# A change to a kernel

A Trainium2 kernel in raw Bass. Each change is traced through the code before it is run; then its result is given, and at the end why.

## The inputs

The reference program's inputs, by name, type and shape:

~~~text
L0_attn_a_x: float32 [2, 1024, 512]
L0_attn_a_w_in: float32 [2560, 512]
L0_attn_a_w_out: float32 [512, 512]
L0_attn_b_Wq1: float32 [512, 512]
L0_attn_b_Wq2: float32 [512, 512]
L0_attn_b_Wk: float32 [512, 512]
L0_attn_b_Wv: float32 [512, 512]
L0_attn_b_Wlam: float32 [512, 16]
L0_attn_b_Wo: float32 [512, 512]
L0_ffn_w_gate_up: float32 [4096, 512]
L0_ffn_w_proj: float32 [512, 2048]
~~~

## The kernel

This version passes the check below. Parts that the changes do not touch are left out, as marked.

~~~python
from contextlib import ExitStack
import concourse.bass as bass
from concourse import mybir
F32 = mybir.dt.float32
F32R = mybir.dt.float32r
BF16 = mybir.dt.bfloat16
F16 = mybir.dt.float16
ALU = mybir.AluOpType
ACT = mybir.ActivationFunctionType
AX = mybir.AxisListType
ds = bass.ds
P = 128
D = 512
NB, S = 2, 1024
NT = NB * S
BLK = 512
NBLK = NT // BLK
TPB = BLK // P
# ... lines 19 to 28 left out
UP = 1024.0
class Steps:
    def __init__(self, eng, sem, per=0, before=0, turn=0):
        self.eng, self.sem, self.per, self.before, self.turn, self.k = eng, sem, per, before, turn, 0
    def did(self, ins):
        ins.then_inc(self.sem, 1)
        self.k += 1
        return ins
    def value(self):
        return self.before + self.turn * self.per + self.k
    def settle(self):
        self.eng.wait_ge(self.sem, self.value())
NAMES = ("q", "k", "v", "a", "g")
COL = {n: i * D for i, n in enumerate(NAMES)}
NSTEP = NBLK * KT
NP = 3
PIECES = NSTEP * NP
DEPTH = 3
HPQ = TPB * (P // HD)
NORMS = [("in", 0, -9), ("in", 1, 0), ("in", 2, 1), ("mid", 0, 4), ("in", 3, 5), ("mid", 1, 8), ("mid", 2, 12),
         ("mid", 3, NSTEP)]
NORM_NTH = {(kind, blk): g for g, (kind, blk, _) in enumerate(NORMS)}
STATS_IN = {at: g for g, (_, _, at) in enumerate(NORMS)}
ROOT_IN = {at + 1: g for g, (_, _, at) in enumerate(NORMS)}
TURN_IN = {at + 2: g for g, (_, _, at) in enumerate(NORMS)}
OUT_IN = {KT * (i + 1): i for i in range(NBLK - 1)}
TURN_USES = []
for _s in range(-1, NSTEP):
    if _s in TURN_IN or _s == -1:
        _g = TURN_IN.get(_s, 0)
        TURN_USES += [("norm", _g, t) for t in range(TPB)]
    if _s in OUT_IN:
        TURN_USES += [("out", OUT_IN[_s], t) for t in range(TPB)]
def lows_by(g, t):
    return sum(TPB for n, (kind, _, _) in enumerate(NORMS) if kind == "mid" and n < g) + t + 1
class FeedForward:
    def __init__(self, nc, ctx, tag, core, gate_up, down, mem):
        sem = lambda n: ctx.enter_context(nc.semaphore(f"{tag}_{n}"))
        self.core, self.gu, self.wd, self.hT = core, gate_up, down, core["hT16"]
        self.h, self.hi, self.lo, self.sg, self.sq, self.acc, self.rinv = mem
        self.made_up, self.gated, self.hidden, self.squared, self.sq_added = (
            sem("made_up"), sem("gated"), sem("hidden"), sem("squared"), sem("sq_added"))
        self.summed, self.rooted, self.scaled, self.high, self.low = (
            sem("summed"), sem("rooted"), sem("scaled"), sem("high"), sem("low"))
        self.down, self.added, self.vec = sem("down"), sem("added"), sem("s_vec")
        self.halves_read = sem("halves_read")
# ... lines 75 to 93 stand in the diff
            between(m)
# ... lines 95 to 101 stand in the diff
            pe.wait_ge(self.low, j * MT + m + 1)
            if m == 0:
                if j == NBLK - 1:
                    pe.wait_ge(self.rooted, NBLK)
                    pe.wait_ge(self.hidden, NBLK * MT)
                elif j:
                    pe.wait_ge(self.added, j * TPB)
            for t in range(TPB):
                for half, src in enumerate((self.hi, self.lo)):
                    last = pe.matmul(self.down_bank(j, t), src[:, m * BLK + t * P:m * BLK + (t + 1) * P],
                                     self.wd[:, m * D:(m + 1) * D],
                                     start=(m + half == 0), stop=(m == MT - 1 and half == 1))
                if m == MT - 1:
# ... lines 115 to 121 stand in the diff
        n = i * MT + m
# ... lines 123 to 129 stand in the diff
        if n >= 2:
            act.wait_ge(self.sq_added, n - 1)
        act.activation(self.sq[m % 2], self.h[:, m * BLK:(m + 1) * BLK], ACT.Square).then_inc(self.squared, 1)
    def root(self, act, i):
# ... lines 134 to 140 stand in the diff
        if i and m < MT - 1:
            act.wait_ge(self.halves_read, (i - 1) * (MT - 1) + m + 1)
        elif i:
            act.wait_ge(self.down, i * TPB)
        act.activation(self.hi[:, m * BLK:(m + 1) * BLK], self.h[:, m * BLK:(m + 1) * BLK],
                       ACT.Copy).then_inc(self.high, 1)
    def gates(self, act, i, between=lambda m: None):
        for m in range(MT):
            self.gate(act, i, m)
            if m:
                self.square(act, i, m - 1)
            between(m)
        self.square(act, i, MT - 1)
    def add_square(self, dve, i, m):
        n = i * MT + m
        dve.wait_ge(self.squared, n + 1)
        if m == 0:
            if i:
                dve.wait_ge(self.summed, i)
            dve.tensor_copy(self.acc, self.sq[0]).then_inc(self.sq_added, 1)
        else:
            dve.wait_ge(self.sq_added, n)
# ... lines 163 to 169 stand in the diff
            self.hidden_unit(dve, i, m)
            if m:
                self.add_square(dve, i, m - 1)
            between(m)
        self.add_square(dve, i, MT - 1)
    def invert(self, dve, i):
        dve.wait_ge(self.rooted, i + 1)
        dve.reciprocal(self.rinv, self.rinv).then_inc(self.vec, 1)
        dve.wait_ge(self.vec, i + 1)
    def scale(self, dve, i, m):
        hm = self.h[:, m * BLK:(m + 1) * BLK]
        dve.tensor_tensor(hm, hm, self.rinv, ALU.mult).then_inc(self.scaled, 1)
    def low_half(self, dve, i, m):
        a, b = m * BLK, (m + 1) * BLK
        dve.wait_ge(self.high, i * MT + m + 1)
        dve.tensor_tensor(self.lo[:, a:b], self.h[:, a:b], self.hi[:, a:b], ALU.subtract).then_inc(self.low, 1)
    def halves(self, dve, i):
        self.invert(dve, i)
        for m in range(MT + 1):
            if m < MT:
                self.scale(dve, i, m)
            if m:
                self.low_half(dve, i, m - 1)
    def first_halves_and_second_block(self, dve, between=lambda m: None):
        self.invert(dve, 0)
        for m in range(MT + 1):
            if m < MT:
                self.scale(dve, 0, m)
            if m:
                self.low_half(dve, 0, m - 1)
                dve.wait_ge(self.low, m)
                self.hidden_unit(dve, 1, m - 1)
            if m > 1:
                self.add_square(dve, 1, m - 2)
            if m < MT:
                between(m)
        self.add_square(dve, 1, MT - 1)
    def add(self, dve, j, t):
        xt = self.core["x"][:, (j * TPB + t) * D:(j * TPB + t + 1) * D]
        dve.scalar_tensor_tensor(xt, self.down_bank(j, t), 1.0 / UP, xt, ALU.mult, ALU.add).then_inc(self.added, 1)
    def adds(self, dve, j):
        for t in range(TPB):
            dve.wait_ge(self.down, j * TPB + t + 1)
            self.add(dve, j, t)
LAST = NORM_NTH["mid", NBLK - 1]
FULL = {j: len(NORMS) + j for j in range(NBLK - 1)}
def phase_first(nc, core, x_in, w_inT, w_outT, w_guT, w_pT, wq1, wq2, wk):
    with ExitStack() as ctx:
        sem = lambda n: ctx.enter_context(nc.semaphore("a_" + n))
# ... lines 219 to 231 left out
        ff = FeedForward(nc, ctx, "f1", core, core["W"][:, 0:KT * 2 * HID], core["W"][:, KT * 2 * HID:], (
            win[:, 0:MT * BLK], parts[:, :].bitcast(F16), yo[:, :].bitcast(F16),
            [win[:, (MT + i) * BLK:(MT + i + 1) * BLK] for i in range(2)],
            [win[:, (MT + 2 + i) * BLK:(MT + 3 + i) * BLK] for i in range(2)], q_sb[:, :], qq[:, :]))
# ... lines 236 to 255 left out
        var_ready, root_ready, rows_ready, turned, kept, low_kept = (
            sem("var_ready"), sem("root_ready"), sem("rows_ready"), sem("turned"), sem("kept"), sem("low_kept"))
        vec, gp = sem("s_vec"), sem("s_gp")
        bank, x = core["banks"], core["x"]
# ... lines 260 to 262 left out
        def ring(s, j):
            return bank[(5 * s + j) % 4]
# ... lines 265 to 268 left out
        def turn_bank(g, t):
            at = 4 + t if g >= LAST else 6 + t % 2
            return bank[at].rearrange("p (k t) -> p k t", k=KT)
        def out_bank(i, t):
            return bank[4 + t if i == NBLK - 1 else 6 + t % 2]
# ... lines 274 to 309 left out
        def _(pe):
            def free(use):
                n = TURN_USES.index(use)
                before = [u for u in TURN_USES[:n] if u[2] % 2 == use[2] % 2]
                if before:
# ... lines 315 to 317 left out
                    elif NORMS[g][0] == "in":
                        pe.wait_ge(kept, g * TPB + t + 1)
                    else:
                        pe.wait_ge(low_kept, lows_by(g, t))
            def turn(g, t):
                if g < LAST:
                    free(("norm", g, t))
                elif g == LAST:
# ... lines 326 to 343 left out
            def project(s, j):
                i, c = divmod(s, KT)
                name = NAMES[j]
                if i == 0:
                    if c == 0:
                        pe.wait_ge(w_loaded[name], 16)
                    elif j == 0:
# ... lines 351 to 355 left out
                elif s:
                    if j == 0:
                        pe.wait_ge(dve_took, 2 * s - 1)
                    elif j == 1:
                        pe.wait_ge(act_took, 3 * s - 1)
                    elif j == 2:
# ... lines 362 to 370 left out
            def group(n):
# ... lines 372 to 374 left out
                pe.matmul(bank[5], core["groupones"][:, :], wabs[n % DEPTH], start=True,
                          stop=True).then_inc(group_summed, 1)
            def head_squares(s):
                pe.wait_ge(squared, s + 1)
                if s:
                    pe.wait_ge(q_scaled, s)
                for t in range(TPB):
                    heads = P // HD
                    last = pe.matmul(bank[4][:, t * heads:(t + 1) * heads], qq[:, t * P:(t + 1) * P],
                                     head_cols[:, :], start=True, stop=True)
                last.then_inc(sq_summed, 1)
            def spread(s):
                pe.wait_ge(spread_root, s + 1)
                for t in range(TPB):
                    last = pe.transpose(bank[4][:, t * P:(t + 1) * P], qq[:, t * P:(t + 1) * P], core["ident"][:, :])
                last.then_inc(spread_done, 1)
            pe.wait_ge(ident_ready, 1)
            for t in range(TPB):
                turn(0, t)
            pe.wait_ge(const_ready, 1)
            for s in range(NSTEP):
                project(s, 0)
                group(NP * s)
                project(s, 1)
                head_squares(s)
                project(s, 2)
                group(NP * s + 1)
                if s in OUT_IN:
                    for t in (0, 1):
                        output(OUT_IN[s], t)
                if s in TURN_IN:
                    for t in (0, 1):
                        turn(TURN_IN[s], t)
                project(s, 3)
                spread(s)
                if s in OUT_IN:
                    for t in (2, 3):
                        output(OUT_IN[s], t)
                if s in TURN_IN:
                    for t in (2, 3):
                        turn(TURN_IN[s], t)
                project(s, 4)
                group(NP * s + 2)
            def weights(m):
                if m < 2:
                    pe.wait_ge(dve_took, 2 * NSTEP - 1 + m)
                    pe.wait_ge(act_took, 3 * NSTEP - 1 + m)
                if m % 4 == 0:
                    pe.wait_ge(made, NP * (NSTEP - KT + 2 + m // 8) + m // 4 % 2 + 1)
            def gated_rest(m):
                if 3 <= m < 7:
# ... lines 426 to 431 stand in the diff
                        turn(FULL[j], (m - 7) // 2)
# ... lines 433 to 441 stand in the diff
            ff.up(pe, 2, between=turn_block(0))
            pe.wait_ge(kept, (FULL[0] + 1) * TPB)
            ff.finish(pe, 1, following=2)
            pe.wait_ge(low_kept, 4 * TPB)
            ff.up(pe, 3, between=turn_block(1))
            pe.wait_ge(kept, (FULL[1] + 1) * TPB)
            ff.finish(pe, 2, following=3)
            ff.finish(pe, 3, between=turn_block(2))
        @block.scalar
        def _(act):
            def load(n):
                s, j = divmod(n, NP)
                i, c = divmod(s, KT)
                if j < 2:
                    src = w_guT[i * P:(i + 1) * P, (2 * c + j) * D:(2 * c + j + 1) * D]
                else:
                    src = w_pT[(i * KT + c) * P:(i * KT + c + 1) * P, :]
                act.dma_start(stage[n % 2], src).then_inc(piece_loaded[n % 2], 16)
            def piece(n):
                act.wait_ge(piece_loaded[n % 2], 16 * (n // 2 + 1))
                if n >= DEPTH:
                    act.wait_ge(made, n - DEPTH + 1)
                act.activation(wabs[n % DEPTH], stage[n % 2], ACT.Abs).then_inc(w_abs, 1)
                act.activation(sign[n % DEPTH], stage[n % 2], ACT.Sign).then_inc(w_sign, 1)
                if n + 2 < PIECES:
                    act.wait_ge(w_sign, n + 1)
                    load(n + 2)
            def root(g):
                act.wait_ge(var_ready, g)
                act.activation(dev[g % 2][:, :], var[g % 2][:, :], ACT.Sqrt).then_inc(root_ready, 1)
            def keep(g, t):
                kind, blk = of(g)
                act.wait_ge(turned, g * TPB + t + 1)
                act.activation(half(blk, 0, t) if kind == "mid" else whole(blk, t), turn_bank(g, t),
                               ACT.Copy).then_inc(kept, 1)
            def first_root_of(t):
                act.wait_ge(first_var, t + 1)
                act.activation(dev[0][:, t:t + 1], var[0][:, t:t + 1], ACT.Sqrt).then_inc(first_root, 1)
            for t in range(2):
                first_root_of(t)
                load(t)
            keep(0, 0)
            for t in range(2, TPB):
                first_root_of(t)
                keep(0, t - 1)
            keep(0, TPB - 1)
            act.preload_act_table_set("sigmoid_and_others")
            act.wait_ge(const_ready, 1)
            for s in range(NSTEP):
# ... lines 491 to 510 left out
                act.activation(qq[:, :].rearrange("p (g d) -> p g d", d=HD),
                               inv_q[:, :].unsqueeze(2).to_broadcast([P, HPQ, HD]),
                               ACT.Sqrt).then_inc(spread_root, 1)
# ... lines 514 to 518 left out
                act.activation(ring(s, 3), ring(s, 3), ACT.Sigmoid, bias=core["two"][:, 0:1]).then_inc(sigmoided, 1)
# ... lines 520 to 534 left out
            def keep_block(j):
                def between(m):
# ... lines 537 to 540 left out
                return between
            ff.gates(act, 0, between=gated_rest)
# ... lines 543 to 550 left out
            for i in range(1, NBLK):
# ... lines 552 to 554 left out
                if i + 1 < NBLK:
                    ff.gates(act, i + 1, between=keep_block(i - 1))
# ... lines 557 to 560 left out
        def _(pool):
# ... lines 562 to 565 left out
            pool.memset(core["ones"][:, :], 1.0).then_inc(zeroed, 1)
# ... lines 567 to 585 left out
        def _(dve):
# ... lines 587 to 596 left out
            did(dve.memset(core["eps_up"][:, :], RMS_EPS / (UP * UP)))
# ... lines 598 to 600 left out
            def normal_stats(g):
# ... lines 602 to 611 left out
                did(dve.tensor_scalar(var[b][:, :], mv[b][:, 1:2 * TPB:2], LN_EPS,
                                      1.0 / (UP * UP) if kind == "mid" else 1.0, ALU.add, ALU.mult))
# ... lines 614 to 624 left out
            def keep_low(g, t):
                kind, blk = of(g)
                if kind == "mid":
                    dve.wait_ge(kept, g * TPB + t + 1)
                    dve.tensor_tensor(half(blk, 1, t), turn_bank(g, t), half(blk, 0, t),
                                      ALU.subtract).then_inc(low_kept, 1)
# ... lines 631 to 633 left out
            def quantise(n):
# ... lines 635 to 638 left out
                dve.tensor_scalar(sc[b], bank[5], 1.0 / GROUP, 1e-8, ALU.mult, ALU.max).then_inc(scaled, 1)
# ... lines 640 to 678 left out
            for s in range(NSTEP):
# ... lines 680 to 683 left out
                if g is not None:
# ... lines 685 to 687 left out
                did(dve.tensor_scalar(mean[:, :], bank[4][:, 0:HPQ], 1.0 / HD, RMS_EPS, ALU.mult, ALU.add))
# ... lines 689 to 692 left out
                if g is not None:
# ... lines 694 to 703 left out
                if g is not None:
# ... lines 705 to 717 left out
                dve.tensor_tensor(prefix[:, :], bank[4], q_sb[:, :], ALU.mult).then_inc(q_scaled, 1)
# ... lines 719 to 725 left out
                if g is not None:
# ... lines 727 to 742 left out
            def norm_block(j):
                def between(m):
# ... lines 745 to 750 left out
                return between
            ff.hidden_units(dve, 0, between=gated_rest)
            ff.first_halves_and_second_block(dve)
            for i in range(1, NBLK):
                ff.halves(dve, i)
                ff.adds(dve, i - 1)
                if i + 1 < NBLK:
                    ff.hidden_units(dve, i + 1, between=norm_block(i - 1))
# ... lines 759 to 762 left out
CQ = S // BLK
QT = S // P
HPT = P // HD
# ... lines 766 to 791 left out
    kind, n, last = name[:-1], int(name[-1]), r == TURNS - 1
# ... lines 793 to 810 left out
EPILOGUE = [("den", UNITS - 1, 1)]
EPILOGUE_BANKS = [7]
PLACES = [(u, i, place) for u in range(UNITS) for i in range(NS) for place in range(2)]
PART_AT, ENDING, STEADY = {}, {}, []
for _n, _at in enumerate(PLACES):
    _job = job_from(*_at)
    if _job:
        STEADY.append(_job)
        _parts = PARTS.get(_job[0], 1)
        for _part in range(_parts):
            assert PLACES[_n + _part] not in PART_AT, (_job, PLACES[_n + _part])
            PART_AT[PLACES[_n + _part]] = (_job, _part)
        ENDING[PLACES[_n + _parts - 1]] = _job
JOBS = PROLOGUE + STEADY + EPILOGUE
JOB_BANK = PROLOGUE_BANKS + [7] * len(STEADY) + EPILOGUE_BANKS
NTH = {job: n for n, job in enumerate(JOBS)}
assert len(NTH) == len(JOBS) == len(JOB_BANK)
ON_DVE = [job[0] in ("norm", "neg") for job in JOBS]
FREED_BY_DVE = [sum(ON_DVE[:n + 1]) for n in range(len(JOBS))]
FREED_BY_ACT = [n + 1 - FREED_BY_DVE[n] for n in range(len(JOBS))]
LAST_ON_BANK = [max([m for m in range(n) if JOB_BANK[m] == JOB_BANK[n]], default=None) for n in range(len(JOBS))]
def row_in(u, i):
    n = u * NS + i + LEAD
    return divmod(n, NR) if n < UNITS * NR else None
def out_in(u, i):
    r, w = divmod(u, 2)
    return (r - 1 + w, OUT_AT[w][i]) if i in OUT_AT[w] and 0 < r + w < TURNS else None
OUTS = [(r, two) for r in range(TURNS - 1) for two in range(QT // 2)]
PAIR_USES = [("row", *divmod(n, NR), a) for n in range(LEAD) for a in range(2)]
for _u in range(UNITS):
    for _i in range(NS):
        PAIR_USES += [("score", _u, _i, a) for a in range(2)]
        if row_in(_u, _i):
            PAIR_USES += [("row", *row_in(_u, _i), a) for a in range(2)]
        if out_in(_u, _i):
            PAIR_USES.append(("out", *out_in(_u, _i), 0))
PAIR_NTH = {use: n for n, use in enumerate(PAIR_USES)}
def summed_by(u, s):
    return sum(1 for t in range(NS) if STEPS[t][1]) * u + sum(1 for t in range(s + 1) if STEPS[t][1])
EARLIER_SUMS = summed_by(UNITS - 2, NS - 1)
def first_weights(sp, core, wq1, wq2, wk):
    by_rows = lambda w: w.rearrange("(k p) n -> p k n", p=P)[:, :, 0:P]
    own = lambda i: core["lent"][:, i * BLK:(i + 1) * BLK].rearrange("p (k n) -> p k n", k=KT)
    sp.dma_start(own(0), by_rows(wk)).then_inc(core["lent_loaded"][0], 16)
    for w, src in enumerate((wq1, wq2)):
        for j in range(HPT):
# ... lines 857 to 863 stand in the diff
        sem = lambda n: ctx.enter_context(nc.semaphore("b_" + n))
        sb = lambda n, w, dt=F32: ctx.enter_context(nc.sbuf_tensor("b_" + n, [P, w], dt))
        lent, lent_loaded = core["lent"], core["lent_loaded"]
        early, middle, down = sb("early", 8 * S), sb("middle", 8 * S), sb("down", 4 * S)
        totals, probs, rest = sb("totals", 2 * HPT * BLK), sb("probs", 2 * HPT * BLK), sb("rest", 3 * BLK)
        kT = [[early[:, w * S:(w + 1) * S], middle[:, w * S:(w + 1) * S]] for w in range(2)]
        qT = [[early[:, (2 + w) * S:(3 + w) * S], middle[:, (2 + w) * S:(3 + w) * S]] for w in range(2)]
        v_rows = [early[:, 4 * S:6 * S], middle[:, 4 * S:6 * S]]
        wv_all, spare = early[:, 6 * S:8 * S], [middle[:, 6 * S + i * BLK:6 * S + (i + 1) * BLK] for i in range(4)]
        wk_sl = [lent[:, 0:BLK], spare[0]]
        wq_sl = [[lent[:, (1 + w) * BLK:(2 + w) * BLK], spare[1 + w]] for w in range(2)]
        last_bias = sb("last_bias", BLK)
        bias = [spare[3].bitcast(BF16), last_bias[:, :].bitcast(BF16)]
        yT = [down[:, 0:S], sb("yT1", S)[:, :]]
        lamT = down[:, S:2 * S]
        y_part = [down[:, 2 * S + i * BLK:2 * S + (i + 1) * BLK] for i in range(2)]
        rden = [down[:, 3 * S + i * BLK:3 * S + (i + 1) * BLK] for i in range(2)]
        total = [totals[:, i * HPT * BLK:(i + 1) * HPT * BLK] for i in range(2)]
        prob = [probs[:, i * HPT * BLK:(i + 1) * HPT * BLK] for i in range(2)]
        wo_sl = [sb(f"wo{i}", D) for i in range(2)]
        lam_all = sb("lam_all", KT * HEADS)
        gu, wd = early[:, :].bitcast(BF16), down[:, :].bitcast(BF16)
        ff = FeedForward(nc, ctx, "f2", core, gu, wd, (
            middle[:, :], totals[:, :].bitcast(F16), probs[:, :].bitcast(F16),
            [lent[:, 0:BLK], lent[:, BLK:2 * BLK]], [lent[:, 2 * BLK:3 * BLK], rest[:, 0:BLK]],
            rest[:, BLK:2 * BLK], rest[:, 2 * BLK:3 * BLK]))
        ones_b, select = sb("ones_b", P, BF16), sb("select", QT)
        maxima = [sb(f"maxima{i}", HPT * QT * CQ) for i in range(2)]
        rounded, neg2, negT = sb("rounded", P, BF16), sb("neg2", P), sb("negT", P, BF16)
        after_part = sb("after_part", 2)
        ident_b, later_key, mask = sb("ident_b", P, BF16), sb("later_key", P, BF16), sb("mask", P)
        lam_dram = nc.dram_tensor("lam_rows", [HEADS, NT], F32).ap()
        wk_loaded, wo_loaded = [lent_loaded[0], sem("wk_loaded1")], [sem(f"wo_loaded{i}") for i in range(2)]
        wq_loaded = [[lent_loaded[1 + w], sem(f"wq_loaded{w}1")] for w in range(2)]
        late_added, late_var, late_root, late_ready = (
            sem("late_added"), sem("late_var"), sem("late_root"), sem("late_ready"))
        wv_loaded, lam_loaded = sem("wv_loaded"), sem("lam_loaded")
        lam_kept, lamT_loaded = sem("lam_kept"), sem("lamT_loaded")
        filled, fill_copied, fill_added = sem("filled"), sem("fill_copied"), sem("fill_added")
        row_done, row_max, neg_ready, bias_ready = (
            sem("row_done"), sem("row_max"), sem("neg_ready"), sem("bias_ready"))
        scored, exped, weighed, summed = sem("scored"), sem("exped"), sem("weighed"), sem("summed")
        y_copied, y_ready, inverted, taken = sem("y_copied"), sem("y_ready"), sem("inverted"), sem("taken")
        out_done, out_added = sem("out_done"), sem("out_added")
        shared = sem("shared")
        turn_ready, high_kept = sem("turn_ready"), sem("high_kept")
# ... lines 910 to 924 left out
        bank, x, hT = core["banks"], core["x"], core["hT"]
# ... lines 926 to 932 left out
        def turn_bank(t):
            return bank[TPB + t].rearrange("p (k t) -> p k t", k=KT)
# ... lines 935 to 948 left out
        def _(sp):
# ... lines 950 to 996 left out
            for q in range(4):
                for part in range(2):
                    cols = slice(part * HID + q * D, part * HID + (q + 1) * D)
# ... lines 1000 to 1009 left out
        def _(pe):
            def free(n):
                m = LAST_ON_BANK[n]
                if m is not None:
# ... lines 1014 to 1017 left out
            def project(weights, r, c, k, to):
                at = ((r // HT * CQ + c) * KT + k) * BLK
                return pe.matmul(to, weights[:, k * P:(k + 1) * P], hT[:, at:at + BLK],
                                 start=(k == 0), stop=(k == KT - 1))
            def fill(job, part):
                n, kind = NTH[job], job[0]
                to = bank[JOB_BANK[n]]
                if part == 0:
                    free(n)
                if kind == "k":
                    _, r, c = job
                    if part == 0:
                        pe.wait_ge(wk_loaded[r % 2], 16 * (r // 2 + 1))
                    last = project(wk_sl[r % 2], r, c, part, to)
                elif kind == "q":
                    _, r, w, c = job
                    if part == 0:
                        pe.wait_ge(wq_loaded[w][r % 2], 16 * HPT * (r // 2 + 1))
                    last = project(wq_sl[w][r % 2], r, c, part, to)
                elif kind == "late":
# ... lines 1038 to 1041 left out
                elif kind == "lam":
# ... lines 1043 to 1049 left out
                elif kind == "v":
# ... lines 1051 to 1053 left out
                    t = 2 * two + part // 2
                    for k in (part % 2 * 2, part % 2 * 2 + 1):
# ... lines 1056 to 1059 left out
                elif kind == "den":
                    _, u, c = job
                    pe.wait_ge(summed, summed_by(u, CHUNK_LAST[c]))
                    if u == UNITS - 1:
                        pe.wait_ge(shared, summed_by(u, CHUNK_LAST[c]) - EARLIER_SUMS)
                    for j in range(HPT):
                        rows = slice(HEAD_AT[j] * HD, (HEAD_AT[j] + 1) * HD)
                        last = pe.matmul(to[rows, :], core["ones"][:, 0:HD], heads(total[(u * CQ + c) % 2])[:, j],
                                         start=True, stop=True)
                elif kind == "neg":
# ... lines 1070 to 1077 left out
                if part == PARTS.get(kind, 1) - 1:
                    last.then_inc(filled, 1)
            def fill_all(job):
                for part in range(PARTS.get(job[0], 1)):
                    fill(job, part)
            def take_pair(use):
                n = PAIR_NTH[use]
                if n >= 3:
# ... lines 1086 to 1088 left out
                    elif kind == "out":
# ... lines 1090 to 1124 left out
            def scores(u, s):
# ... lines 1126 to 1137 left out
                for a in range(2):
                    if not diagonal:
                        to.append(take_pair(("score", u, s, a)))
                    for j in (2 * a, 2 * a + 1):
                        rows = slice(j * HD, (j + 1) * HD)
                        pe.matmul(to[a][:, j % 2, off:BLK], ones_b[rows, :],
                                  bias[u % 2][rows, c * BLK + off:(c + 1) * BLK],
# ... lines 1145 to 1150 left out
            def weigh(u, s):
# ... lines 1152 to 1159 left out
                for j in range(HPT):
                    pe.wait_ge(exped, (u * NS + s) * 2 + j // 2 + 1)
                    at = kt * 2 * P + r % 2 * P + (w * 2 + j % 2) * HD
                    last = pe.matmul(bank[6][HEAD_AT[j] * HD:(HEAD_AT[j] + 1) * HD, off:BLK],
# ... lines 1164 to 1176 left out
                    scores(u, i)
                    if u * NS + i:
                        weigh(*divmod(u * NS + i - 1, NS))
                    if i in FILL_BEFORE_ROWS and (u, i, 0) in PART_AT:
                        fill(*PART_AT[u, i, 0])
                    if row_in(u, i):
                        row(*row_in(u, i))
                    if i not in FILL_BEFORE_ROWS and (u, i, 0) in PART_AT:
                        fill(*PART_AT[u, i, 0])
                    if (u, i, 1) in PART_AT:
                        fill(*PART_AT[u, i, 1])
                    if out_in(u, i):
                        output(*out_in(u, i))
            weigh(UNITS - 1, NS - 1)
            def weights(m):
                if m == 0:
                    pe.wait_ge(exped, 2 * NS * UNITS)
                if m % 4 == 0:
                    pe.wait_ge(quarter_loaded[m // 4], 32)
            def tail_output(t):
                if t == 0:
                    pe.wait_ge(wo_loaded[(TURNS - 1) % 2], 16 * ((TURNS - 1) // 2 + 1))
                    pe.wait_ge(y_copied, UNITS * CQ)
                    pe.wait_ge(fill_copied, FREED_BY_ACT[-1])
                    pe.wait_ge(fill_added, FREED_BY_DVE[-1])
                pe.wait_ge(y_ready, CQ * UNITS - 1 + t // TPB)
                if t >= TPB:
                    pe.wait_ge(tail_added, t - TPB + 1)
                pe.matmul(bank[TPB + t % TPB], yT[(TURNS - 1) % 2][:, t * P:(t + 1) * P],
                          wo_sl[(TURNS - 1) % 2][:, :], start=True, stop=True).then_inc(tail_done, 1)
            def tail_turn(blk, t):
                if blk == 1:
                    pe.wait_ge(tail_added, TPB + t + 1)
                elif blk == 2:
                    pe.wait_ge(tail_low, t + 1)
                else:
                    pe.wait_ge(ff.added, t + 1)
                pe.wait_ge(tail_rows, (blk - 1) * TPB + t + 1)
                for k in range(KT):
                    last = pe.transpose(turn_bank(t)[:, k], tail_row(t)[:, k * P:(k + 1) * P], core["ident"][:, :])
                last.then_inc(tail_turned, 1)
            def between(i):
                def hook(m):
                    if i == 0 and m == 0:
                        for job in EPILOGUE:
# ... lines 1222 to 1232 stand in the diff
            pe.wait_ge(down_loaded, 16)
            ff.finish(pe, 0, following=1)
            ff.up(pe, 2, between=between(2))
            pe.wait_ge(tail_low, 3 * TPB)
            ff.finish(pe, 1, following=2)
            ff.up(pe, 3)
            ff.finish(pe, 2, following=3)
            ff.finish(pe, 3)
        @block.scalar
        def _(act):
            def copy_out(job):
                n, kind = NTH[job], job[0]
                src = bank[JOB_BANK[n]]
                if ON_DVE[n]:
                    if kind == "norm":
                        act.wait_ge(filled, n + 1)
                        act.activation(halved(job[1], 0, job[2]), src.rearrange("p (k t) -> p k t", k=KT),
                                       ACT.Copy).then_inc(high_kept, 1)
                    return
                act.wait_ge(filled, n + 1)
                if kind == "k":
                    _, r, c = job
                    half, cols = P // 2, slice(c * BLK, (c + 1) * BLK)
                    for w in range(2):
                        own = slice(w * half, (w + 1) * half)
                        other = slice((1 - w) * half, (2 - w) * half)
                        act.activation(kT[w][r % 2][own, cols], src[own, :], ACT.Copy)
                        last = act.activation(kT[w][r % 2][other, cols], src[own, :], ACT.Copy)
                elif kind == "q":
                    _, r, w, c = job
                    last = act.activation(qT[w][r % 2][:, c * BLK:(c + 1) * BLK], src, ACT.Copy)
                elif kind == "late":
                    at = (NBLK - 1) * KT * BLK
                    last = act.activation(
                        hT[:, at:at + KT * BLK].rearrange("p (k t) -> p k t", k=KT)[:, :, job[1] * P:(job[1] + 1) * P],
                        src.rearrange("p (k t) -> p k t", k=KT), ACT.Copy)
                elif kind == "lam":
                    for j in range(NBLK):
                        own = slice(j * HD, j * HD + HEADS)
                        last = act.activation(yT[0][own, 0:BLK], src[own, :], ACT.Sigmoid)
                elif kind == "v":
                    _, pair, part = job
                    last = act.activation(v_rows[pair % 2][:, part * 4 * P:(part + 1) * 4 * P], src, ACT.Copy)
                elif kind == "den":
                    _, u, c = job
# ... lines 1278 to 1282 left out
            def weigh_out(u, c):
# ... lines 1284 to 1287 left out
                act.activation(y_part[k % 2][:, :], bank[6][:, :], ACT.Copy).then_inc(y_copied, 1)
            def exps(u, s):
# ... lines 1290 to 1294 left out
                elif summed_by(u, s) > 2:
                    act.wait_ge(summed, summed_by(u, s) - 2)
# ... lines 1297 to 1299 left out
                for a in range(2):
                    act.wait_ge(scored, 2 * g + a + 1)
                    act.activation(held(u, s)[:, 2 * a:2 * a + 2, off:BLK], pair_banks(("score", u, s, a))[:, :, off:BLK],
                                   ACT.Exp, scale=SCALE).then_inc(exped, 1)
            copy_out(PROLOGUE[0])
            act.wait_ge(late_var, 1)
            act.activation(l_root[:, :], l_var[:, :], ACT.Sqrt).then_inc(late_root, 1)
            for job in PROLOGUE[1:]:
                copy_out(job)
            for u in range(UNITS):
                for i in range(NS):
# ... lines 1311 to 1315 left out
                    if u == UNITS - 2 and i == 0:
                        act.wait_ge(early_var, 1)
                        act.activation(e_root[:, :], e_var[:, :], ACT.Sqrt).then_inc(early_root, 1)
# ... lines 1319 to 1322 left out
            def between(i):
                def hook(m):
# ... lines 1325 to 1327 left out
                    if i == 0 and m == 14:
                        act.wait_ge(tail_var, 1)
                        act.activation(t_root[:, :], t_var[:, :], ACT.Sqrt).then_inc(tail_root, 1)
                    if m - 1 in TURN_AT.get(i, {}):
                        blk, t = TURN_AT[i][m - 1]
# ... lines 1333 to 1335 left out
            ff.gates(act, 0, between=between(0))
            ff.root(act, 0)
            for m in range(MT):
# ... lines 1339 to 1342 left out
                between(1)(m)
            ff.square(act, 1, MT - 1)
            for i in range(1, NBLK):
# ... lines 1346 to 1348 left out
                if i + 1 < NBLK:
                    ff.gates(act, i + 1, between=between(i + 1))
        @block.gpsimd
        def _(pool):
# ... lines 1353 to 1356 left out
            def spread(u):
                pool.wait_ge(fill_added, FREED_BY_DVE[NTH[("neg", u)]])
                for c in range(CQ):
                    pool.tensor_tensor(
                        bias[u % 2][:, c * BLK:(c + 1) * BLK].rearrange("p (t q) -> p t q", t=TPB),
# ... lines 1362 to 1364 left out
            def add_up(u, s):
# ... lines 1366 to 1370 left out
                if n > 1:
                    pool.wait_ge(summed, n - 1)
                own = slice(0, 2 if u == UNITS - 1 else HPT)
                acc = heads(total[(u * CQ + c) % 2])[:, own, off:BLK]
                pool.tensor_tensor(acc, acc, held(u, s)[:, own, off:BLK], ALU.add).then_inc(summed, 1)
            def take(u, c):
                k, (r, w) = u * CQ + c, divmod(u, 2)
                part, yc = y_part[k % 2][:, :], yT[r % 2][:, c * BLK:(c + 1) * BLK]
# ... lines 1379 to 1382 left out
                if not w:
                    if r >= 2:
                        pool.wait_ge(out_added, OUTS.index((r - 1, 0)))
                    pool.tensor_tensor(yc, part, rden[k % 2][:, :], ALU.mult).then_inc(y_ready, 1)
                else:
# ... lines 1388 to 1390 left out
                    pool.tensor_tensor(part, part, rden[k % 2][:, :], ALU.mult).then_inc(taken, 1)
                    pool.wait_ge(taken, m + 1)
                    pool.tensor_tensor(part, part, lamT[:, c * BLK:(c + 1) * BLK], ALU.mult).then_inc(taken, 1)
                    pool.wait_ge(taken, m + 2)
                    pool.wait_ge(y_ready, k - 1)
                    pool.tensor_tensor(yc, yc, part, ALU.subtract).then_inc(y_ready, 1)
# ... lines 1397 to 1408 left out
        def _(dve):
# ... lines 1410 to 1436 left out
            def share_sum(u, s):
# ... lines 1438 to 1444 left out
                acc = heads(total[(u * CQ + c) % 2])[:, 2:HPT, off:BLK]
                dve.tensor_tensor(acc, acc, held(u, s)[:, 2:HPT, off:BLK], ALU.add).then_inc(shared, 1)
# ... lines 1447 to 1456 left out
            def split(job):
                n, u = NTH[job], job[1]
                src = bank[JOB_BANK[n]][:, 0:P]
                dve.wait_ge(filled, n + 1)
                for part in range(2):
                    v.did(dve.tensor_copy(rounded[:, :], src))
                    v.settle()
                    v.did(dve.scalar_tensor_tensor(src, rounded[:, :], after_part[:, part:part + 1], src,
# ... lines 1465 to 1469 left out
            def finish(job):
# ... lines 1471 to 1474 left out
                src = bank[JOB_BANK[n]]
# ... lines 1476 to 1495 left out
            def early_stats(part):
                if part == 0:
                    dve.wait_ge(out_added, OUTS.index((HT, 0)))
                for t in (2 * part, 2 * part + 1):
                    v.did(dve.bn_stats(e_stats[:, 6 * t:6 * t + 6], x[:, t * D:(t + 1) * D]))
                if part == QT // 2 - 1:
# ... lines 1502 to 1505 left out
                    v.did(dve.tensor_scalar(e_var[:, :], e_mv[:, 1:2 * QT:2], LN_EPS, 1.0 / (UP * UP),
# ... lines 1507 to 1519 left out
            for t in range(TPB):
                xt = x[:, (NT // P - TPB + t) * D:(NT // P - TPB + t + 1) * D]
                dve.scalar_tensor_tensor(xt, bank[t], 1.0 / UP, xt, ALU.mult, ALU.add).then_inc(late_added, 1)
# ... lines 1523 to 1552 left out
                    for place in range(2):
                        if (u, i, place) in ENDING and ON_DVE[NTH[ENDING[u, i, place]]]:
                            finish(ENDING[u, i, place])
                    if out_in(u, i):
                        add_out(*out_in(u, i))
                    if i in INVERT_AT:
                        c, half = INVERT_AT[i]
                        if u >= c:
                            invert(u - c, c, half)
                    if u == UNITS - 3 and i < QT // 2:
                        early_stats(i)
                    if u == UNITS - 1 and STEPS[i][1]:
                        share_sum(u, i)
            dve.wait_ge(out_added, len(OUTS))
            def x_tile(n):
                return x[:, n * D:(n + 1) * D]
            def tail_add(t):
                dve.wait_ge(tail_done, t + 1)
                dve.tensor_tensor(x_tile(QT + t), x_tile(QT + t), bank[TPB + t % TPB], ALU.add).then_inc(tail_added, 1)
            def tail_stats():
                dve.wait_ge(tail_added, QT)
                for t in range(QT):
                    v.did(dve.bn_stats(t_stats[:, 6 * t:6 * t + 6], x_tile(QT + t)))
                v.settle()
                for t in range(QT):
                    v.did(dve.bn_aggr(t_mv[:, 2 * t:2 * t + 2], t_stats[:, 6 * t:6 * t + 6]))
                v.settle()
                dve.tensor_scalar(t_var[:, :], t_mv[:, 1:2 * QT:2], LN_EPS, 1.0 / (UP * UP),
                                  ALU.add, ALU.mult).then_inc(tail_var, 1)
            def tail_norm(blk):
                if blk > 1:
                    dve.wait_ge(tail_turned, (blk - 1) * TPB)
                if blk == 2:
                    dve.wait_ge(tail_root, 1)
                    v.did(dve.reciprocal(t_inv[:, :], t_root[:, :]))
                    v.settle()
                for t in range(TPB):
                    n = blk * TPB + t
                    mv, inv = (e_mv, e_inv) if blk < 2 else (t_mv, t_inv)
                    at = n % QT
                    dve.tensor_scalar(tail_row(t), x_tile(n), mv[:, 2 * at:2 * at + 1], inv[:, at:at + 1],
                                      ALU.subtract, ALU.mult).then_inc(tail_rows, 1)
            def between(i):
                def hook(m):
                    if i == 0 and m == 0:
                        for part in range(2):
# ... lines 1599 to 1605 stand in the diff
                    if m - 1 in TURN_AT.get(i, {}):
                        blk, t = TURN_AT[i][m - 1]
                        dve.wait_ge(tail_high, (blk - 1) * TPB + t + 1)
                        dve.tensor_tensor(halved(blk, 1, t), turn_bank(t), halved(blk, 0, t),
                                          ALU.subtract).then_inc(tail_low, 1)
                return hook
            ff.hidden_units(dve, 0, between=between(0))
            ff.first_halves_and_second_block(dve, between=between(1))
            for i in range(1, NBLK):
                ff.halves(dve, i)
                ff.adds(dve, i - 1)
                if i + 1 < NBLK:
                    ff.hidden_units(dve, i + 1, between=between(i + 1))
            ff.adds(dve, NBLK - 1)
def build(nc, x, w_inT, w_outT, wq1, wq2, wk, wv, wlam, wo, w_guT, w_pT, out):
    nc.disable_value_cache = True
    with ExitStack() as ctx:
        sb = lambda n, w, dt=F32: ctx.enter_context(nc.sbuf_tensor(n, [P, w], dt))
        core = {
            "x": sb("x", NT // P * D), "hT": sb("hT", KT * NT),
            "ident": sb("ident", P), "ones": sb("ones", P),
            "groupones": sb("groupones", P, BF16),
            "two": sb("two", 1), "eps_up": sb("eps_up", 1),
        }
        core["hT16"] = core["hT"][:, :].bitcast(F16)
        core["psum"] = ctx.enter_context(nc.psum_tensor("psum", [P, 8 * BLK], F32))
        core["banks"] = [core["psum"][:, i * BLK:(i + 1) * BLK] for i in range(8)]
        core["norm_banks"] = core["banks"][6:8]
        wide = [P, KT * 2 * HID + MT * D]
        core["W_dram"] = nc.dram_tensor("ternary", wide, BF16).ap()
        lent_width = 3 * BLK
        core["lent"] = sb("lent", lent_width)[:, :]
        core["lent_loaded"] = [ctx.enter_context(nc.semaphore(f"lent_loaded{i}")) for i in range(3)]
        with nc.sbuf_tensor("W", wide, BF16) as core["W"]:
            phase_first(nc, core, x, w_inT, w_outT, w_guT, w_pT, wq1, wq2, wk)
        phase_rest(nc, core, wq1, wq2, wk, wv, wlam, wo, out)
def layout(inputs):
    import numpy as _np
    a = {n: _np.asarray(v) for n, v in inputs.items()}
    turn = lambda w: _np.ascontiguousarray(w.T)
    by_turn = lambda w: _np.ascontiguousarray(
        w.reshape(D, 2, HT, P // 2).transpose(0, 2, 1, 3).reshape(D, D))
    return {
        "in_x": _np.ascontiguousarray(a["L0_attn_a_x"].reshape(NT, D)),
        "in_w_inT": turn(a["L0_attn_a_w_in"]), "in_w_outT": turn(a["L0_attn_a_w_out"]),
        "in_wq1": a["L0_attn_b_Wq1"], "in_wq2": a["L0_attn_b_Wq2"], "in_wk": by_turn(a["L0_attn_b_Wk"]),
# ... lines 1652 to 1667 left out
~~~

## The check

Each version is built for the chip and then run in the instruction-level simulator with its race detector on. The run must end, and the outputs must be finite and agree with the reference within bounds. A version can fail by a data race, a semaphore race, a deadlock, NaN or inf, wrong values, a read of memory that it has not written, or a refusal by the build. The simulator fills memory that was never written with NaN and refuses most reads of bytes that still belong to an earlier tile. The race detector takes semaphore waits and drains, with what follows from them, as order. Queue order serves between TensorE's matmuls and transposes, except in the row-tile case below; on another engine it does not order a compute instruction's write after an earlier compute instruction's read, whatever the distance. It also counts as data races, when nothing orders them, two engines on one PSUM bank and 32-partition quadrant, reads included; two matmuls from different row tiles of one tiling mode into one bank and quadrant; and two Pool instructions in which different Q7 cores both read or both write the same 16 partitions, the cores being counted from each operand's start partition. A wait on an engine's compute instruction covers its earlier compute instructions. Most reads of SBUF or PSUM bytes last written under another tensor's name are refused, padding included.

## Change 1, to the kernel above

~~~diff
--- before.py
+++ after.py
@@ -75,19 +75,27 @@
         self.bank = core["banks"]
     def down_bank(self, j, t):
         return self.bank[t if j == NBLK - 1 else TPB + t]
+    def up_bank(self, i, m):
+        return m * 2 if i == 1 and m < 4 else m % 2 * 2
+    def sum_bank(self, i):
+        return self.bank[2 if i else 6]
     def up(self, pe, i, weights=lambda m: None, between=lambda m: None):
         for m in range(MT):
             n = i * MT + m
             weights(m)
-            if n >= 2:
+            if i == 1 and m in (4, 5):
+                pe.wait_ge(self.hidden, n - 3)
+            elif n >= 2 and not (i == 1 and m in (2, 3)):
                 pe.wait_ge(self.hidden, n - 1)
-            if m == 1 and i:
+            if i == 1 and m == 3:
+                pe.wait_ge(self.rooted, 1)
+            if i > 1 and m == 1:
                 pe.wait_ge(self.rooted, i)
             for part, col in enumerate((m * P, HID + m * P)):
                 for k in range(KT):
                     for half in range(2):
                         at = ((i * 2 + half) * KT + k) * BLK
-                        last = pe.matmul(self.bank[m % 2 * 2 + part],
+                        last = pe.matmul(self.bank[self.up_bank(i, m) + part],
                                          self.gu[:, k * 2 * HID + col:k * 2 * HID + col + P], self.hT[:, at:at + BLK],
                                          start=(k + half == 0), stop=(k == KT - 1 and half == 1))
             last.then_inc(self.made_up, 1)
@@ -95,7 +103,7 @@
     def sum_squares(self, pe, i):
         pe.wait_ge(self.sq_added, i * MT + MT)
         pe.wait_ge(self.hidden, i * MT + MT)
-        pe.matmul(self.bank[2], self.core["ones"][:, :], self.acc, start=True, stop=True).then_inc(self.summed, 1)
+        pe.matmul(self.sum_bank(i), self.core["ones"][:, :], self.acc, start=True, stop=True).then_inc(self.summed, 1)
     def finish(self, pe, j, following=None, between=lambda m: None):
         for m in range(MT):
             pe.wait_ge(self.high, j * MT + m + 1)
@@ -115,7 +123,7 @@
                     last.then_inc(self.down, 1)
             if m < MT - 1:
                 last.then_inc(self.halves_read, 1)
-            if m == 1 and following is not None:
+            if m == (1 if j else 2) and following is not None:
                 self.sum_squares(pe, following)
             between(m)
     def gate(self, act, i, m):
@@ -123,7 +131,7 @@
         act.wait_ge(self.made_up, n + 1)
         if n >= 2:
             act.wait_ge(self.hidden, n - 1)
-        act.activation(self.sg[m % 2], self.bank[m % 2 * 2], ACT.Silu, scale=1.0 / UP).then_inc(self.gated, 1)
+        act.activation(self.sg[m % 2], self.bank[self.up_bank(i, m)], ACT.Silu, scale=1.0 / UP).then_inc(self.gated, 1)
     def square(self, act, i, m):
         n = i * MT + m
         act.wait_ge(self.hidden, n + 1)
@@ -134,7 +142,7 @@
         act.wait_ge(self.summed, i + 1)
         if i:
             act.wait_ge(self.scaled, i * MT)
-        act.activation(self.rinv, self.bank[2], ACT.Sqrt, bias=self.core["eps_up"][:, 0:1],
+        act.activation(self.rinv, self.sum_bank(i), ACT.Sqrt, bias=self.core["eps_up"][:, 0:1],
                        scale=1.0 / (HID * UP * UP)).then_inc(self.rooted, 1)
     def high_half(self, act, i, m):
         act.wait_ge(self.scaled, i * MT + m + 1)
@@ -163,7 +171,7 @@
             dve.tensor_tensor(self.acc, self.acc, self.sq[m % 2], ALU.add).then_inc(self.sq_added, 1)
     def hidden_unit(self, dve, i, m):
         dve.wait_ge(self.gated, i * MT + m + 1)
-        dve.scalar_tensor_tensor(self.h[:, m * BLK:(m + 1) * BLK], self.bank[m % 2 * 2 + 1], 1.0 / UP,
+        dve.scalar_tensor_tensor(self.h[:, m * BLK:(m + 1) * BLK], self.bank[self.up_bank(i, m) + 1], 1.0 / UP,
                                  self.sg[m % 2], ALU.mult, ALU.mult).then_inc(self.hidden, 1)
     def hidden_units(self, dve, i, between=lambda m: None):
         for m in range(MT):
@@ -426,6 +434,12 @@
                     output(NBLK - 1, m - 3)
                 if 10 <= m < 14:
                     turn(LAST, m - 10)
+            def last_turns_read(m):
+                if m == 0:
+                    pe.wait_ge(low_kept, 4 * TPB)
+            def first_sum(m):
+                if m == 0:
+                    ff.sum_squares(pe, 0)
             def turn_block(j):
                 def between(m):
                     if m in (7, 9, 11, 13):
@@ -433,9 +447,8 @@
                 return between
             pe.wait_ge(low_kept, TPB)
             ff.up(pe, 0, weights=weights, between=gated_rest)
-            ff.sum_squares(pe, 0)
             pe.wait_ge(low_kept, 2 * TPB)
-            ff.up(pe, 1)
+            ff.up(pe, 1, weights=last_turns_read, between=first_sum)
             pe.wait_ge(made, PIECES)
             ff.finish(pe, 0, following=1)
             pe.wait_ge(low_kept, 3 * TPB)
@@ -857,7 +870,7 @@
             sp.dma_start(own(1 + w)[:, :, j * HD:(j + 1) * HD],
                          by_rows(src)[:, :, HEAD_AT[j] * HD:(HEAD_AT[j] + 1) * HD]
                          ).then_inc(core["lent_loaded"][1 + w], 16)
-TURN_AT = {0: {11 + t: (1, t) for t in range(TPB)}, 1: {3 + 2 * t: (2, t) for t in range(TPB)},
+TURN_AT = {0: {11 + t: (1, t) for t in range(TPB)}, 1: {5 + 2 * t: (2, t) for t in range(TPB)},
            2: {7 + 2 * t: (3, t) for t in range(TPB)}}
 def phase_rest(nc, core, wq1, wq2, wk, wv, wlam, wo, out):
     with ExitStack() as ctx:
@@ -1222,11 +1235,12 @@
                             fill_all(job)
                     if i == 0 and 3 <= m < 3 + QT:
                         tail_output(m - 3)
+                    if i == 1 and m == 0:
+                        ff.sum_squares(pe, 0)
                     if m in TURN_AT.get(i, {}):
                         tail_turn(*TURN_AT[i][m])
                 return hook
             ff.up(pe, 0, weights=weights, between=between(0))
-            ff.sum_squares(pe, 0)
             pe.wait_ge(tail_low, TPB)
             ff.up(pe, 1, between=between(1))
             pe.wait_ge(tail_low, 2 * TPB)
@@ -1599,7 +1613,7 @@
                             invert(UNITS - 1, 1, part)
                     if i == 0 and 4 <= m < 4 + QT:
                         tail_add(m - 4)
-                    if (i, m) in ((0, 8), (1, 0), (2, 1)):
+                    if (i, m) in ((0, 8), (1, 2), (2, 1)):
                         tail_norm(i + 1)
                     if (i, m) == (0, 12):
                         tail_stats()
~~~

### Trace

1. Hunks in order.
 - New `up_bank`: block 1 with m<4 uses bank pairs 0-1, 2-3, 4-5, 6-7; everything else alternates 0-1 and 2-3. New `sum_bank`: bank 6 for block 0, otherwise bank 2.
 - `up`: changed waits on `hidden` and `rooted`, and the output bank.
 - `sum_squares`, `root`, `gate`, `hidden_unit`: the bank they touch.
 - `finish`: the sum for the following block moves to m==2 when j is 0.
 - First phase PE: `last_turns_read`, `first_sum`; the sum of block 0 goes inside `up(1)` after m=0.
 - `TURN_AT[1]`: from 3,5,7,9 to 5,7,9,11.
 - Second phase PE: the sum moves into the block 1 hook at m=0.
 - DVE: `tail_norm(2)` moves from (1,0) to (1,2).

2. MT. `m % 4 == 0` indexes four quarters through `quarter_loaded[m // 4]`, and the turns of block 0 reach m=14. MT is 16, so block 1 has n = 16+m.

3. Are the reuse waits in `up(1)` right between up matmuls?
 - m=0: `hidden`>=15 covers (0,14) on banks 0-1. m=1: `hidden`>=16 covers (0,15) on banks 2-3.
 - m=2 and m=3 have no `hidden` wait, because they take fresh banks.
 - m=4: n-3=17 is unit (1,0) on banks 0-1. m=5: 18 is unit (1,1) on banks 2-3. m=6: 21 is unit (1,4). m=15: 30 is unit (1,13).
 `hidden` follows `gated` on DVE, so the ACT read of each lower bank is covered too. Up against up is closed.

4. Block 0's sum on bank 6, and the m=2,3 matmuls, in the first phase. The last users of banks 4-7 are the LAST turns, on `bank[4 + t]`. `pe.wait_ge(low_kept, 4 * TPB)` at m=0 covers the DVE reads, and `keep_low` itself waits on `kept`, which covers the ACT reads. The sum then writes bank 6, `root(0)` reads it after `summed`, and m=3 waits `rooted`>=1 before it writes banks 6-7. Bank 2 no longer holds that sum, so dropping the m=1 wait for i=1 loses nothing.

5. The same in the second phase. Block 1's turns in `TURN_AT[0]` use banks 4-7, and `pe.wait_ge(tail_low, TPB)` precedes `up(1)`. DVE raises `tail_low` after waiting `tail_high`. Banks 4-7 are therefore free when the sum and m=2,3 reach them.

6. Can the delayed sum deadlock? `sum_squares(0)` needs `sq_added`>=16 and `hidden`>=16, both from `hidden_units(0)`, which needs no matmul of block 1. `invert(0)` then gets `rooted`=1, and hidden unit (1,0) runs. PE at m=4 needs 17, which follows. At m=5 PE needs `tail_rows`>=5, raised in DVE's hook at m=2, which needs only gate (1,1). No cycle appears.

7. `finish(0)` writes banks 4-7. Have gate and hidden units (1,2) and (1,3) left them? `up(1)` has waited `hidden`>=30 at m=15, and the second phase adds `tail_low`>=8 for the turns. Settled. `sum_squares(1)` at m==2 writes bank 2 after `hidden`>=32, and `up(2)` waits `rooted`>=2 at m=1, so bank 2 stays ordered.

8. Block 1's turns in the second phase write `turn_bank(t)` = `bank[TPB + t]`, so banks 4 to 7, and banks 4-7 now also hold up outputs of m=2 and m=3. The first, `tail_turn(2, 0)`, is issued after the matmuls of m=5 and writes bank 4. The earlier content is the gate half of (1,2), read by ACT through `self.bank[self.up_bank(i, m)]` = bank 4. What orders that read before the transpose?
 - `up(1)` at m=5: `hidden`>=18, which is unit (1,1). Gate (1,2) is implied only by 19.
 - `pe.wait_ge(tail_low, t + 1)`: 1, a block 0 event.
 - `pe.wait_ge(tail_rows, (blk - 1) * TPB + t + 1)`: 5, the first row of `tail_norm(2)`.

9. Does `tail_rows`=5 imply gate (1,2)? In `first_halves_and_second_block`, DVE trip m=2 issues `scale(0, 2)`, `low_half(0, 1)`, `hidden_unit(1, 1)`, `add_square(1, 0)`, then `between(2)`, hence `tail_norm(2)`. Its ACT waits so far are at most `high`>=2, `gated`>=18 and `squared`>=17; `tail_norm(2)` adds `tail_turned`>=4 and `tail_root`>=1, the latter from block 0. `gated`>=19 is first waited for in trip m=3, after the rows. The ACT loop over block 1 is partly left out (lines 1339-1342), but the trailing `ff.square(act, 1, MT - 1)` fits square m-1 following gate m, which puts `square(1, 0)` before gate (1,2). None of the counts above then includes that gate.

10. A later PE wait does not help: `hidden`>=21 comes at m=6, after the transpose at m=5. The transposes in queue order follow only PE's own matmuls of m=2. So the ACT read and the TensorE write on bank 4, all four quadrants, are unordered. The Trainium skill's PSUM page states that two engines on one bank and quadrant collide and that the hardware does not arbitrate.

11. The other turns: (2,1) at m=7 on bank 5 follows `hidden`>=22; (2,2) at m=9 and (2,3) at m=11 are later still, so units (1,2) and (1,3) are done. Only t=0 is exposed. DVE's and ACT's matching hooks at m=6,8,10,12 lie inside MT. The first phase has no turns in `up(1)`.

12. Weighing: every bank rotation, sum and root wait closes, and no cycle or wrong operand was found. The one open pair is gate (1,2) reading bank 4 against `tail_turn(2, 0)` writing it, one hidden unit short of ordered. A detector that orders by semaphore waits should report it as a data race on PSUM, ahead of any wrong value.

Verdict before the run: it fails with a data race (chance of passing: 8 in 100).

### Result

The version failed with a data race.

~~~text
PsumBankConflict: PSUM bank conflict (core 0): PE WRITE(psum) and the earlier Activation READ(psum) both use PSUM bank 4, partitions 0-31, and nothing orders them: the earlier instruction is Activation instruction #1128 and engine PE is only synchronized with Activation instructions through #1127.
Prior Instruction I-16703 : ACT Activation wait:S[f2_hidden]>=17 out=[dt.float32@lent_set:[[1536, 128], [1, 512]]] in=[dt.float32@psum_set+2048:[[4096, 128], [1, 512]], 0, 0.0009765625, 0] func=ActivationFunctionType.Silu  update:S[f2_gated]++1
Current Instruction I-13653 :  PE Matmult wait:S[b_tail_rows]>=5 out=[dt.float32@psum_set+2048:[[4096, 128], [1, 128]]] in=[dt.float32@ident_set:[[128, 128], [1, 128]], dt.float32@b_early_rows0_set:[[512, 128], [1, 128]]] start_tensor_calc=True stop_tensor_calc=True is_transpose=True tile_size=(128, 128) tile_position=(0, 0) 
~~~

## Trying a fix

Steps 8 to 10 found this. Activation #1128, Silu with `f2_hidden`>=17, is gate (1,2) reading bank 4; the PE transpose with `b_tail_rows`>=5 is `tail_turn(2, 0)`. PE is synchronized only through #1127. `hidden`>=19 supplies the order and keeps the turn at m=5.

~~~diff
--- before.py
+++ after.py
@@ -1222,4 +1222,5 @@
                     pe.wait_ge(tail_added, TPB + t + 1)
                 elif blk == 2:
+                    pe.wait_ge(ff.hidden, MT + 3)
                     pe.wait_ge(tail_low, t + 1)
                 else:
~~~

The count 19 is raised by hidden unit (1,2), which has waited `gated`>=19, so it orders both readers of banks 4 and 5. The later turns already follow larger counts. The new risk is a deadlock, but that unit needs only matmuls up to m=2, the first sum and its root, all issued earlier, and DVE writes the rows before it. A second fault hidden behind the first is possible but none is visible. Chance of passing: 90 in 100.

The patched version passed the check.

The run confirms that the pair is now ordered and that the run ends; the patched version was not run on a chip. It cures the fault: PE waits for hidden unit (1,2), which follows gate (1,2), the reader of bank 4, and all turns keep their places. For bank 4 alone a wait for `gated`>=19 would be enough; `hidden`>=19 also waits for the reader of bank 5. "needs only matmuls up to m=2, the first sum and its root" is false: DVE first passes `tail_norm(2)`, which also waits `tail_turned`>=4 and `tail_root`>=1, both from block 0's loop. The argument against a deadlock also rests on ACT's loop over block 1, of which lines 1339 to 1342 are left out; that the run ended supports it.

## Why change 1 failed

Two engines may not touch one PSUM bank and quadrant unless waits or drains, with what follows from them, order the two accesses; the PSUM page of the Trainium skill says that such accesses collide when they happen at the same time and that hardware does not arbitrate. Before the change, up matmuls stayed on banks 0-3, so turns on banks 4-7 met no up output. On a chip the transpose could also overwrite gate inputs still being read. Harm is possible there, depending on timing (not run).

The trace in hindsight. The forecast before the first run was right, for the right cause. Steps 8 to 10 decided it.

Step 6 is false in "which needs only gate (1,1)". The rows in DVE's hook at m=2 also need `high`>=2, `squared`>=17, `tail_turned`>=4 and `tail_root`>=1, as step 9 itself lists. Its finding of no cycle is not contradicted: the failing run got past the `tail_rows`>=5 wait, and the patched version, which adds a wait for `hidden`>=19 at the same turns, ends.

Step 9 inferred the order of square (1,0) and gate (1,2) on ACT from partly left-out lines, and its conclusion that no count includes that gate agrees with the message. Its list of ACT waits is not complete: it leaves out `rooted`>=1 from `invert(0)`, among others, but ACT raises that in `ff.root(act, 0)` before its loop over block 1, so the conclusion stands. The patched version's pass bears out the bank, sum and root checks of steps 3 to 7 for the simulator only.

To carry over. When a change spreads matmul outputs over PSUM banks that interleaved transposes also use, take each transpose at its issue point and count whether the waits already met cover the last reader of that bank, on every engine that reads it.
